# A change to a kernel

A Trainium2 kernel in raw Bass for eight cores. Each change is traced through the code before it is run; then its result is given, and at the end why.

## The inputs

From the reference program:

~~~python
kernel_name = 'mk_prb_d1_jaxref_2048_974eb0'
def setup_inputs(seed: int = 0):
    np.random.seed(seed)
    _w = jnp.asarray
    def _L0_attn_setup():
        import jax, jax.numpy as jnp
        import numpy as np
        NUM_HEADS = 16
        WINDOW = 128
        PERSIST = 16
        key = jax.random.key(seed)
        ks = jax.random.split(key, 6)
        B, S, D, L = (2, 2048, 2048, 512)
        sd = 1.0 / np.sqrt(D)
        sl = 1.0 / np.sqrt(L)
        return {'x': jax.random.normal(ks[0], (B, S, D), dtype=jnp.float32), 'Wq': jax.random.normal(ks[1], (D, D), dtype=jnp.float32) * sd, 'Wkv': jax.random.normal(ks[2], (D, L), dtype=jnp.float32) * sd, 'Wk': jax.random.normal(ks[3], (L, D), dtype=jnp.float32) * sl, 'Wv': jax.random.normal(ks[4], (L, D), dtype=jnp.float32) * sl, 'Wo': jax.random.normal(ks[5], (D, D), dtype=jnp.float32) * sd}
    _L0_attn_in = _L0_attn_setup()
    def _L0_ffn_setup():
        import jax, jax.numpy as jnp
        import numpy as np
        B, S, D, DFF = (4, 4096, 2048, 8192)
        CAPACITY_FACTOR = 0.5
        K = int(CAPACITY_FACTOR * S)
        key = jax.random.key(seed)
        ks = jax.random.split(key, 5)
        hidden_states = jax.random.normal(ks[0], (B, S, D), dtype=jnp.float32)
        router_weight = jax.random.normal(ks[1], (D,), dtype=jnp.float32) * 0.02
        router_bias = jnp.zeros((1,), dtype=jnp.float32)
        w1 = jax.random.normal(ks[2], (D, DFF), dtype=jnp.float32) * (1.0 / np.sqrt(D))
        b1 = jnp.zeros((DFF,), dtype=jnp.float32)
        w2 = jax.random.normal(ks[3], (DFF, D), dtype=jnp.float32) * (1.0 / np.sqrt(DFF))
        b2 = jnp.zeros((D,), dtype=jnp.float32)
        return {'hidden_states': hidden_states, 'router_weight': router_weight, 'router_bias': router_bias, 'w1': w1, 'b1': b1, 'w2': w2, 'b2': b2}
    _L0_ffn_in = _L0_ffn_setup()
    _d = {
        "L0_attn_x": _L0_attn_in["x"],
        "L0_attn_Wq": _L0_attn_in["Wq"],
        "L0_attn_Wkv": _L0_attn_in["Wkv"],
        "L0_attn_Wk": _L0_attn_in["Wk"],
        "L0_attn_Wv": _L0_attn_in["Wv"],
        "L0_attn_Wo": _L0_attn_in["Wo"],
        "L0_ffn_router_weight": _L0_ffn_in["router_weight"],
        "L0_ffn_router_bias": _L0_ffn_in["router_bias"],
        "L0_ffn_w1": _L0_ffn_in["w1"],
        "L0_ffn_b1": _L0_ffn_in["b1"],
        "L0_ffn_w2": _L0_ffn_in["w2"],
        "L0_ffn_b2": _L0_ffn_in["b2"],
    }
    _x0 = _d["L0_attn_x"]
    _d["L0_attn_x"] = jax.random.normal(jax.random.fold_in(jax.random.key(seed), 1), (16, 2048, 2048), dtype=_x0.dtype)
    del _x0
    return _d
~~~

## The kernel

This version passes the check below. Parts that the changes do not touch are left out, as marked.

~~~python
import numpy as np
import ml_dtypes
import concourse.bass as bass
import concourse.mybir as mybir
from concourse.bass_utils import run_bass_kernel_spmd
F32 = mybir.dt.float32
BF16 = mybir.dt.bfloat16
AF = mybir.ActivationFunctionType
ALU = mybir.AluOpType
AX = mybir.AxisListType
BF = ml_dtypes.bfloat16
NCORES = 8
BPC = 2
S = 2048
# ... lines 15 to 17 left out
H = 16
HD = 128
PER = 16
BLK = 512
NB = BPC * S // BLK
BPB = S // BLK
NS = BLK // 128
NIT = NS * H
N_IT = NB * NIT
FB = 1024
NFB = BPC * S // FB
FS = FB // 128
# ... lines 30 to 41 stand in the diff
    j = np.arange(256)[None, :]
    m[0, :, :256][(j >= 128) & (j <= 128 + r)] = 0.0
# ... lines 44 to 47 left out
class Plan:
    def __init__(self):
        self.units = []
        self.index = {}
        self.ring = []
        self.ring_end = []
        self.first_tile = {}
        self.parts = {}
# ... lines 56 to 61 stand in the diff
            self.transposes(0, u)
# ... lines 63 to 68 stand in the diff
        self.base = [(m, sl, pr) for m in range(NB - 1) for sl in range(4) for pr in range(2)]
        self.base += [(NB - 1, sl, pr) for pr in range(2) for sl in range(4)]
    def tiles(self, ids):
        n = len(self.ring)
        self.ring += ids
        self.ring_end += [None] * len(ids)
        return n
    def unit(self, key, engine, n=None):
        g = len(self.units)
        self.units.append(key)
        self.index[key] = g
        self.first_tile[g] = n
        self.n_evac[engine] += 1
# ... lines 82 to 113 stand in the diff
            todo.append((self.unit(key, engine, n), 0, 1))
        def halves(key, engine, n):
            g = self.unit(key, engine, n)
            todo.append((g, 0, 2))
            todo.append((g, 1, 2))
        def out(m, subs):
# ... lines 120 to 151 left out
        if 0 <= p < NB:
# ... lines 153 to 155 left out
            for part in todo:
                key = self.units[part[0]]
                c = cost[key[0]]
                first = 2 * H + 5 if key[:2] == ("wo", p) else 0
# ... lines 160 to 162 left out
        else:
            first = 0 if p < 0 else 4
# ... lines 165 to 174 left out
def build():
    nc = bass.Bass("TRN2", target_bir_lowering=False)
    P = Plan()
    U = P.index
# ... lines 179 to 185 left out
    rb_d = nc.dram_tensor("rb", [1], F32, kind="ExternalInput").ap()
    w1_d = nc.dram_tensor("w1", [Dm, DFF], F32, kind="ExternalInput").ap()
    b1_d = nc.dram_tensor("b1", [DFF], F32, kind="ExternalInput").ap()
    w2_d = nc.dram_tensor("w2", [DFF, Dm], F32, kind="ExternalInput").ap()
    b2_d = nc.dram_tensor("b2", [Dm], F32, kind="ExternalInput").ap()
# ... lines 191 to 196 stand in the diff
    masks_d = nc.inline_tensor(_build_masks(), "masks").ap()
    def tile_source(t):
        if t < T_WQ:
            w, r, c = wkv_d, t, 0
        elif t < T_WK:
            w, r, c = wq_d, (t - T_WQ) % 4, (t - T_WQ) // 4
        elif t < T_WV:
            w, r, c = wk_d, 0, t - T_WK
        elif t < T_WO:
            w, r, c = wv_d, 0, t - T_WV
        elif t < T_W1:
            w, r, c = wo_d, (t - T_WO) % 4, (t - T_WO) // 4
        elif t < T_W2:
            w, r, c = w1_d, (t - T_W1) % 4, (t - T_W1) // 4
        else:
            q, rest = (t - T_W2) // 16, (t - T_W2) % 16
            w, r, c = w2_d, q * 4 + rest % 4, rest // 4
        return w[r * 512:(r + 1) * 512,
                 c * 512:(c + 1) * 512].rearrange("(c p) n -> p c n", p=128)
    _BASE = 16512
    def A(name, shape, dtype, offset):
        return nc.alloc_sbuf_tensor_at(name, shape, dtype, offset=_BASE + offset)
    ring = [A("ring%d" % j, [128, 4, 512], BF16, 4096 * j) for j in range(RT)]
# ... lines 220 to 228 left out
    b2bc = A("b2bc", [128, 4, 512], BF16, o + 3072)
    s0c = A("s0c", [128, NB * NS], F32, o + 7168)
    s1c = A("s1c", [128, NB * NS], F32, o + 7296)
# ... lines 232 to 235 left out
    gcol = A("gcol", [128, NB * NS], F32, o + 7840)
# ... lines 237 to 246 left out
    o_acc, o_hT, o_xnT, o_ln = o, o + 65536, o + 98304, o + 131072
    acc = A("acc", [128, 4, FS, 512], F32, o_acc)
    hT = A("hT", [128, 16, FB], BF16, o_hT)
    xnT2 = A("xnT2", [128, 2, 16, BLK], BF16, o_xnT)
# ... lines 251 to 256 stand in the diff
    vbuf = A("vbuf", [128, KS, Dm], BF16, o_acc + 16384)
    base = [A("base%d" % j, [128, 2, 512], F32, o_acc + 40960 + 4096 * j)
            for j in range(RB)]
    kbuf = A("kbuf", [128, KS, H, 128], BF16, o_hT)
    kvlatT = A("kvlatT", [128, 4, BLK], BF16, o_hT + 24576)
# ... lines 262 to 267 left out
    def bank(g):
        if g < P.ffn_units:
            return ps_f[g % 8]
        return ps_d[(g - P.ffn_units) % 4]
    def sem(name):
        return nc.alloc_semaphore(name)
    d_id, d_b1, d_mask, d_small = sem("d_id"), sem("d_b1"), sem("d_mask"), sem("d_small")
    v_set, g_zero = sem("v_set"), sem("g_zero")
    lc_ring = [sem("lc_ring%d" % j) for j in range(RT)]
    st_ring = [sem("st_ring%d" % j) for j in range(RT)]
    l_ring = [sem("l_ring%d" % j) for j in range(RT)]
    c_att = sem("c_att")
    t_d, v_d, a_d = sem("t_d"), sem("v_d"), sem("a_d")
    l_x0 = [sem("l_x0_%d" % j) for j in range(FS)]
# ... lines 282 to 287 stand in the diff
    l_base = [sem("l_base%d" % j) for j in range(RB)]
    st_y = [sem("st_y%d" % j) for j in range(RB)]
    l_xnT = [sem("l_xnT%d" % j) for j in range(2)]
    v_per = sem("v_per")
    t_sc, v_msk, v_max, a_exp, v_inv, v_p = (sem("t_sc"), sem("v_msk"), sem("v_max"),
                                             sem("a_exp"), sem("v_inv"), sem("v_p"))
    t_pT, a_pT, t_av, a_av = sem("t_pT"), sem("a_pT"), sem("t_av"), sem("a_av")
    evac_sem = {"V": v_d, "A": a_d}
    def wait_evicted(e, key):
        engine, n = P.evacuated(key)
        e.wait_ge(evac_sem[engine], n)
# ... lines 299 to 302 left out
    def wait_tile(e, n):
        j = n % RT
        if n < N_FT:
            e.wait_ge(lc_ring[j], 16 * (n // RT + 1))
        else:
            e.wait_ge(l_ring[j], 16 * (n // RT + 1 - len(range(j, N_FT, RT))))
    def wait_stored(e, n):
        e.wait_ge(st_ring[n % RT], 16 * (n // RT + 1))
# ... lines 311 to 321 stand in the diff
        return n % KS
    def window(it):
        t = it // NIT % BPB * NS + it % NIT // H
        return t >= 1, t >= 2
    def columns(it):
        back, first = window(it)
        return slice(0 if back else 128, 272 if first else 256)
    def tensor_program(e):
        def chunk(n, c):
            return ring[(n + c // 4) % RT], c % 4
        def bank_free(g):
            if g >= P.ffn_units + 4:
                engine, n = P.evac[g - 4]
                e.wait_ge(evac_sem[engine], n)
            elif g >= P.ffn_units:
                wait_ffn_evicted(e, g - P.ffn_units)
            elif g >= 8:
                engine, n = P.evac[g - 8]
                e.wait_ge(evac_sem[engine], n)
        def setup():
# ... lines 342 to 344 left out
            e.transpose(as_bf(ps_f[U["rw",]])[:, 0:16], stg_bf[:],
                        id_bf[0:16, 0:16]).then_inc(t_d, 1)
            e.wait_ge(d_b1, 16)
            e.transpose(ps_f[U["b1",]][:, 0:64], stg_f32[:],
                        id_f32[0:64, 0:64]).then_inc(t_d, 1)
            e.matmul(ps_f[U["rb",]][:, 0:1], ones_row[:], rb_sb[:],
                     start=True, stop=True).then_inc(t_d, 1)
            for j in range(4):
                e.matmul(ps_f[U["b2", j]][:], ones_row[:],
                         b2stage[0:1, j * 512:(j + 1) * 512],
                         start=True, stop=True).then_inc(t_d, 1)
        def transposes(g):
            fb, u, hf = P.units[g][1:]
            bank_free(g)
            if fb == 0:
                e.wait_ge(a_xn, u + 1)
                src = xn0[u % 6]
            else:
                e.wait_ge(v_xn, (fb - 1) * FS + u + 1)
                src = xn[u % 2]
            for c in range(8):
                i = e.transpose(as_bf(bank(g))[:, c * 128:(c + 1) * 128],
                                src[:, hf * 8 + c, :], id_bf[:])
            i.then_inc(t_d, 1)
        def gate(g):
            hf = P.units[g][2]
# ... lines 371 to 376 stand in the diff
                                 xnT2[:, hf, c, s * 128:(s + 1) * 128],
                                 rwT[:, c:c + 1], start=(c == 0), stop=(c == 15))
            i.then_inc(t_d, 1)
        def ffn1(g):
            fb, q, j, half = P.units[g][1:]
# ... lines 382 to 389 stand in the diff
                    wait_tile(e, n + c // 4)
# ... lines 391 to 396 stand in the diff
            n = P.first_tile[g]
            bank_free(g)
            for c in range(16):
# ... lines 400 to 406 stand in the diff
            i.then_inc(t_d, 1)
        def dense(g, part, parts):
            key = P.units[g]
            kind, m = key[0], key[1]
            ps, n = bank(g), P.first_tile[g]
# ... lines 412 to 450 left out
            if part == parts - 1:
                i.then_inc(t_d, 1)
        def scores(it):
# ... lines 454 to 464 left out
            back, first = window(it)
            q = qT[m % 2][:, h, s * 128:(s + 1) * 128]
            a, b = slot_k(m * NS + s + KS - 1), slot_k(m * NS + s)
            ps = ps_s[b2]
# ... lines 469 to 479 left out
        def transpose_p(it):
# ... lines 481 to 486 left out
            back, first = window(it)
# ... lines 488 to 492 left out
        def attend(it):
# ... lines 494 to 503 left out
            back, first = window(it)
# ... lines 505 to 514 left out
        for g in range(U["b2", 3] + 1, P.ffn_units):
            kind = P.units[g][0]
            if kind == "tr":
                transposes(g)
            elif kind == "gate":
# ... lines 520 to 525 stand in the diff
            it = p * NIT + l
            if 0 <= it < N_IT and p >= 0:
# ... lines 528 to 534 left out
    def vector_program(e):
# ... lines 536 to 540 left out
        def norm_stats(fb, u):
            nonlocal n_bn
            if fb == 0:
                e.wait_ge(l_x0[u], 16)
            else:
                e.wait_ge(l_x[u % 2], 16 * ((fb - 1) * 4 + u // 2 + 1))
            for k in range(4):
                src = acc[:, k, u, :] if fb == 0 else xln[u % 2][:, k * 512:(k + 1) * 512]
                e.bn_stats(bnst[u % 2][:, k * 6:(k + 1) * 6], src).then_inc(v_bn, 1)
            n_bn += 4
        def norm_var(fb, u):
            i = fb * FS + u
            e.wait_ge(v_bn, n_bn)
            e.bn_aggr(mvar[u % 2][:], bnst[u % 2][:]).then_inc(v_mv, 1)
            e.wait_ge(v_mv, i + 1)
            e.tensor_scalar(vareps[:, i:i + 1], mvar[u % 2][:, 1:2], EPS, None,
                            ALU.add).then_inc(v_var, 1)
        def norm_coef(fb, u):
            i = fb * FS + u
            e.wait_ge(g_rstd, i + 1)
            e.tensor_scalar(s0c[:, i:i + 1], rstd[:, i:i + 1], 1.0, None,
                            ALU.add).then_inc(v_s, 1)
            e.scalar_tensor_tensor(s1c[:, i:i + 1], mvar[u % 2][:, 0:1], -1.0,
                                   rstd[:, i:i + 1], ALU.mult, ALU.mult).then_inc(v_s, 1)
        def norm_apply(fb, u):
            i = fb * FS + u
# ... lines 567 to 589 stand in the diff
                            ALU.add).then_inc(v_gate, 1)
# ... lines 591 to 611 stand in the diff
            if q == 0:
                e.wait_ge(v_b2, (fb * 4 + sl) * FS + s + 1)
            else:
                wait_evicted(e, ("f2", fb, q - 1, sl, s))
            e.wait_ge(t_d, g + 1)
            e.scalar_tensor_tensor(acc[:, sl, s, :], bank(g)[:], gcol[:, r:r + 1],
                                   acc[:, sl, s, :], ALU.mult, ALU.add).then_inc(v_d, 1)
        e.wait_ge(v_set, 2)
        for u in range(FS):
            norm_stats(0, u)
# ... lines 622 to 655 stand in the diff
            ps = bank(g)
            e.wait_ge(t_d, g + 1)
            if kind == "q":
                i = e.tensor_scalar(qT[m % 2][:, key[2], :], ps[:], SCALE, None, ALU.mult)
            elif kind == "v":
                t, s = key[2], key[3]
                if m == 0 and t == 0 and s == 0:
                    for sl in range(4):
                        e.wait_ge(st_acc[sl], 16 * NFB)
# ... lines 665 to 673 left out
            i.then_inc(v_d, 1)
# ... lines 675 to 681 left out
        def mask(it):
# ... lines 683 to 685 left out
            ps = ps_s[it % 2]
            e.wait_ge(t_sc, it + 1)
            e.tensor_tensor(ps[:, cols], ps[:, cols], masks_sb[:, min(t, 2), cols],
                            ALU.add).then_inc(v_msk, 1)
# ... lines 690 to 696 left out
        def normalize(it):
# ... lines 698 to 700 left out
            e.tensor_scalar(p, p, rinv[b4][:], None, ALU.mult).then_inc(v_p, 1)
        e.wait_ge(d_mask, 48)
        before = []
        for p, l in P.slots:
# ... lines 705 to 708 left out
            before = P.finished((p, l))
# ... lines 710 to 719 left out
    def scalar_program(e):
# ... lines 721 to 724 left out
        def setup():
            for key in [("rw",), ("b1",), ("rb",)] + [("b2", j) for j in range(4)]:
                ps = bank(U[key])
                e.wait_ge(t_d, U[key] + 1)
# ... lines 729 to 736 left out
                i.then_inc(a_d, 1)
        def apply_first(u):
            e.wait_ge(v_s, 2 * (u + 1))
            if u >= 6:
                e.wait_ge(t_d, U["tr", 0, u - 6, 1] + 1)
# ... lines 742 to 758 stand in the diff
            g = U["gate", fb, hf]
            r = fb * FS + hf * 4
            if fb == 0 and hf == 0:
                wait_evicted(e, ("rb",))
# ... lines 763 to 775 stand in the diff
            wait_evicted(e, ("tr", fb, hf * 4 + 3, 1))
            e.dma_start(out=xnT_d[fb * 2 + hf], in_=xnT2[:, hf, :, :]).then_inc(st_xnT, 16)
        setup()
# ... lines 779 to 819 stand in the diff
            ps = bank(g)
            e.wait_ge(t_d, g + 1)
            if kind == "kvl":
                i = e.copy(kvlatT[:, key[2], :], ps[:])
            elif kind == "k":
# ... lines 825 to 834 left out
            i.then_inc(a_d, 1)
# ... lines 836 to 846 left out
        def copy_pT(it):
# ... lines 848 to 850 left out
            back, first = window(it)
            cols = slice(0 if back else 128, 384 if first else 256)
            e.copy(pT_sb[it % 2][:, cols], as_bf(ps_p)[:, cols]).then_inc(a_pT, 1)
# ... lines 854 to 858 left out
        before = []
        for p, l in P.slots:
# ... lines 861 to 868 left out
            before = P.finished((p, l))
            if p >= 0 and 0 <= it < N_IT:
                exponent(it)
    def sync_program(e):
# ... lines 873 to 879 left out
                e.dma_start(out=stg_f32[:], in_=b1_d.rearrange("(p c) -> p c", c=128)
                            ).then_inc(d_b1, 16)
# ... lines 882 to 901 stand in the diff
                        if m >= 2:
                            e.wait_ge(t_d, U["q", m - 2, 15] + 1)
# ... lines 904 to 910 stand in the diff
        e.dma_start(out=stg_bf[:], in_=rw_d.rearrange("(p c) -> p c", c=128)
                    ).then_inc(d_small, 16)
        e.dma_start(out=rb_sb[:], in_=rb_d[None, :]).then_inc(d_small, 16)
        e.dma_start(out=b2stage[:], in_=b2_d[None, :]).then_inc(d_small, 16)
        def load_cast(n):
# ... lines 916 to 921 stand in the diff
            i = fb * FS + u
# ... lines 923 to 928 stand in the diff
        def load_acc(fb, sl):
            row = fb * FB
            e.wait_ge(st_acc[sl], 16 * fb)
            e.dma_start(out=acc[:, sl, :, :],
                        in_=x_d[row // S, row % S:row % S + FB, sl * 512:(sl + 1) * 512]
                        .rearrange("(s p) n -> p s n", p=128)).then_inc(l_acc[sl], 16)
# ... lines 935 to 939 left out
        for n in range(4, RT):
            load_cast(n)
        for u in range(4, FS):
            inverse_std(0, u)
        casts = iter(range(T_W1))
# ... lines 945 to 992 stand in the diff
            e.wait_ge(st_acc[sl], 16 * NFB)
        def load_base(n):
# ... lines 995 to 1000 left out
        def store_y(n):
            m, sl, pr = P.base[n]
            row = m * BLK + pr * 256
# ... lines 1004 to 1076 left out
~~~

## The check

Each version is built for the chip and then run in the instruction-level simulator with its race detector on. The run must end, and the outputs must be finite and agree with the reference within bounds. A version can fail by a data race, a semaphore race, a deadlock, NaN or inf, wrong values, a read of memory that it has not written, or a refusal by the build. The simulator fills memory that was never written with NaN and refuses most reads of bytes that still belong to an earlier tile. The race detector takes semaphore waits and drains, with what follows from them, as order. Queue order serves between TensorE's matmuls and transposes, except in the row-tile case below; on another engine it does not order a compute instruction's write after an earlier compute instruction's read, whatever the distance. It also counts as data races, when nothing orders them, two engines on one PSUM bank and 32-partition quadrant, reads included; two matmuls from different row tiles of one tiling mode into one bank and quadrant; and two Pool instructions in which different Q7 cores both read or both write the same 16 partitions, the cores being counted from each operand's start partition. A wait on an engine's compute instruction covers its earlier compute instructions. Most reads of SBUF or PSUM bytes last written under another tensor's name are refused, padding included.

## Change 1, to the kernel above

~~~diff
--- before.py
+++ after.py
@@ -30,12 +30,19 @@
 SCALE = float(1.0 / np.sqrt(HD))
 NEGBIG = -1.0e30
 EPS = 1e-5
-RT = 10
+RT = 8
 KS = 6
 RB = 6
 T_WKV, T_WQ, T_WK, T_WV, T_WO, T_W1, T_W2 = 0, 4, 20, 24, 28, 44, 108
 N_TILES = 172
 N_FT = N_TILES - T_W1
+T_S1 = N_TILES
+PRODUCTS = (1, 2, 4, 3, 5, 6, 7)
+SUMS = (1, 2, 5, 6, 7)
+LN_AT = (0, 3, 5, 8, 10, 13, 15, 18)
+TR_AT = tuple(i + 4 for i in LN_AT)
+GATE_AT = 26
+XB_AT = (24, 26, 28)
 def _build_masks():
     m = np.full((3, 128, 272), NEGBIG, dtype=np.float32)
     r = np.arange(128)[:, None]
@@ -56,6 +63,7 @@
         self.nslots = {}
         self.evac = []
         self.n_evac = {"V": 0, "A": 0}
+        self.gelu = {}
         for key in [("rw",), ("b1",), ("rb",)] + [("b2", j) for j in range(4)]:
             self.unit(key, "A")
         for u in range(4):
@@ -63,6 +71,7 @@
         for fb in range(NFB):
             self.ffn(fb)
         self.ffn_units = len(self.units)
+        self.ffn_tiles = len(self.ring)
         for p in range(-1, NB + 1):
             self.period(p)
         self.slots = [(p, l) for p in range(-1, NB + 1) for l in range(self.nslots[p])]
@@ -82,32 +91,51 @@
         self.evac.append((engine, self.n_evac[engine]))
         return g
     def transposes(self, fb, u):
-        self.unit(("tr", fb, u, 0), "V")
-        self.unit(("tr", fb, u, 1), "A" if fb == 0 else "V")
+        self.unit(("tr", fb, u, 0), "V" if fb == 0 else "A")
+        self.unit(("tr", fb, u, 1), "A")
     def ffn(self, fb):
         for q in range(4):
             for g in range(4):
-                n = self.tiles([T_W1 + (q * 4 + g) * 4 + r for r in range(4)])
-                first = q == 0 and g == 0
-                order = [(jj, half) for jj in range(4) for half in range(2)]
-                if first:
-                    order = [(jj, half) for half in range(2) for jj in range(4)]
-                for jj, half in order:
-                    self.unit(("f1", fb, q, g * 4 + jj, half), "A", n)
-                    if fb == 0 and first and half == 0:
-                        self.transposes(0, 4 + jj)
-                self.ring_end[n:n + 4] = [len(self.units)] * 4
-                if q == 0 and g == 1:
-                    self.unit(("gate", fb, 0), "A")
-                    self.unit(("gate", fb, 1), "A")
+                if fb == 0:
+                    self.group_first(q, g)
+                else:
+                    self.group(fb, q, g)
             for sl in range(4):
                 n = self.tiles([T_W2 + (q * 4 + sl) * 4 + r for r in range(4)])
                 for s in range(FS):
                     self.unit(("f2", fb, q, sl, s), "V", n)
                     i = sl * FS + s
-                    if q == 3 and fb + 1 < NFB and i % 3 == 2 and i // 3 < FS:
-                        self.transposes(fb + 1, i // 3)
+                    if q == 3 and fb + 1 < NFB:
+                        if i in TR_AT:
+                            self.transposes(fb + 1, TR_AT.index(i))
+                        if i == GATE_AT:
+                            self.unit(("gate", fb + 1, 0), "A")
+                            self.unit(("gate", fb + 1, 1), "A")
                 self.ring_end[n:n + 4] = [len(self.units)] * 4
+    def group_first(self, q, g):
+        n = self.tiles([T_W1 + (q * 4 + g) * 4 + r for r in range(4)])
+        first = q == 0 and g == 0
+        order = [(jj, half) for jj in range(4) for half in range(2)]
+        if first:
+            order = [(jj, half) for half in range(2) for jj in range(4)]
+        for jj, half in order:
+            self.unit(("f1", 0, q, g * 4 + jj, half), "A", n)
+            self.gelu[0, q, g * 4 + jj, half] = self.n_evac["A"]
+            if first and half == 0:
+                self.transposes(0, 4 + jj)
+        self.ring_end[n:n + 4] = [len(self.units)] * 4
+        if q == 0 and g == 1:
+            self.unit(("gate", 0, 0), "A")
+            self.unit(("gate", 0, 1), "A")
+    def group(self, fb, q, g):
+        n = self.tiles([T_S1 + (q * 4 + g) * 7 + k - 1 for k in PRODUCTS])
+        for jp in range(2):
+            for i, k in enumerate(PRODUCTS):
+                self.unit(("s1", fb, q, g, jp, k), "V", n + i)
+                self.ring_end[n + i] = len(self.units)
+            for row, half in ((1, 0), (0, 1), (1, 1), (0, 0)):
+                self.n_evac["A"] += 1
+                self.gelu[fb, q, g * 4 + row * 2 + jp, half] = self.n_evac["A"]
     def period(self, p):
         todo = []
         def whole(key, engine, n):
@@ -191,6 +219,7 @@
     y_d = nc.dram_tensor("y", [BPC, S, Dm], F32, kind="ExternalOutput").ap()
     wt_d = nc.dram_tensor("wt", [N_TILES, 128, 4, 512], BF16).ap()
     xnT_d = nc.dram_tensor("xnT_d", [NB, 128, 16, BLK], BF16).ap()
+    ws_d = nc.dram_tensor("ws", [16 * 7, 128, 8, 256], BF16).ap()
     acc_d = nc.dram_tensor("acc_d", [NFB, 4, 128, FS, 512], F32).ap()
     id_bf_d = nc.inline_tensor(np.eye(128, dtype=BF), "id_bf").ap()
     id_f32_d = nc.inline_tensor(np.eye(128, dtype=np.float32), "id_f32").ap()
@@ -251,6 +280,10 @@
     xln = [A("xln%d" % j, [128, Dm], F32, o_ln + 8192 * j) for j in range(2)]
     xn = [A("xn%d" % j, [128, 16, 128], BF16, o_ln + 16384 + 4096 * j) for j in range(2)]
     xn0 = [A("xn0_%d" % j, [128, 16, 128], BF16, o_ln + 4096 * j) for j in range(6)]
+    cmb = [A("cmb%d" % j, [128, 8, 256], BF16, o_ln + 24576 + 4096 * j) for j in range(2)]
+    tmp = [A("tmp%d" % j, [128, 512], F32, o_ln + 24576 + 2048 * j) for j in range(4)]
+    xb = {k: A("xb%d" % k, [128, 8, BLK], BF16, o_ln + 8192 * j)
+          for j, k in enumerate((1, 4, 3))}
     b2stage = A("b2stage", [1, Dm], BF16, o_hT + 28672)
     qT = [A("qT0", [128, H, BLK], BF16, o_ln), A("qT1", [128, H, BLK], BF16, o_acc)]
     vper = [A("vper%d" % j, [128, Dm], BF16, o_ln + 16384 + 4096 * j) for j in range(2)]
@@ -282,6 +315,8 @@
     l_x = [sem("l_x%d" % j) for j in range(2)]
     v_bn, v_mv, v_var, g_rstd = sem("v_bn"), sem("v_mv"), sem("v_var"), sem("g_rstd")
     v_s, a_xn, v_xn, st_xnT = sem("v_s"), sem("a_xn"), sem("v_xn"), sem("st_xnT")
+    v_cmb, st_cmb = sem("v_cmb"), [sem("st_cmb%d" % j) for j in range(2)]
+    v_xb, g_xb = sem("v_xb"), sem("g_xb")
     l_acc = [sem("l_acc%d" % j) for j in range(4)]
     st_acc = [sem("st_acc%d" % j) for j in range(4)]
     v_gate, v_ini, v_b2 = sem("v_gate"), sem("v_ini"), sem("v_b2")
@@ -311,11 +346,16 @@
     def x_rows(fb, u):
         row = fb * FB + u * 128
         return x_d[row // S, row % S:row % S + 128, :]
-    def var_unit(fb, u):
-        if u < 2:
-            return U["f1", fb - 1, 3, 0, 0]
-        i = 3 * u - 3
-        return U["f2", fb - 1, 3, i // FS, i % FS]
+    def blocks_of_w1(n):
+        return {(row, kk): [ring[(n + 2 * kk + r) % RT][:, :, row * 256:(row + 1) * 256]
+                            for r in range(2)]
+                for row in range(2) for kk in range(2)}
+    def block_of_xn(kk, half):
+        return xnT2[:, half, kk * 8:(kk + 1) * 8, :]
+    xn_operand = {1: xb[1][:], 2: block_of_xn(0, 0), 3: xb[3][:], 4: xb[4][:],
+                  5: block_of_xn(1, 1), 6: block_of_xn(0, 1), 7: block_of_xn(1, 0)}
+    def wait_hidden(e, fb, q, j, half):
+        e.wait_ge(a_d, P.gelu[fb, q, j, half])
     def base_n(m, sl, s):
         return P.base.index((m, sl, s // 2))
     def slot_k(n):
@@ -371,6 +411,8 @@
             bank_free(g)
             if g == U["gate", 0, 0]:
                 wait_evicted(e, ("rw",))
+            wait_evicted(e, ("tr", P.units[g][1], hf * 4 + 3, 0))
+            wait_evicted(e, ("tr", P.units[g][1], hf * 4 + 3, 1))
             for s in range(4):
                 for c in range(16):
                     i = e.matmul(bank(g)[:, s:s + 1],
@@ -382,8 +424,8 @@
             n = P.first_tile[g]
             bank_free(g)
             if q == 0 and j == 0:
-                wait_evicted(e, ("tr", fb, half * 4 + 3, 0))
-                wait_evicted(e, ("tr", fb, half * 4 + 3, 1))
+                wait_evicted(e, ("tr", 0, half * 4 + 3, 0))
+                wait_evicted(e, ("tr", 0, half * 4 + 3, 1))
             jj = j % 4
             for c in range(16):
                 if jj == 0 and half == 0 and c % 4 == 0:
@@ -391,6 +433,22 @@
                 w, cc = chunk(n, c)
                 i = e.matmul(bank(g)[:], w[:, cc, jj * 128:(jj + 1) * 128],
                              xnT2[:, half, c, :], start=(c == 0), stop=(c == 15))
+            i.then_inc(t_d, 1)
+        def product(g):
+            fb, q, g4, jp, k = P.units[g][1:]
+            n = P.first_tile[g]
+            bank_free(g)
+            if jp == 0:
+                wait_tile(e, n)
+            if q == 0 and g4 == 0 and jp == 0:
+                if k in (4, 3, 1):
+                    e.wait_ge(v_xb, 3 * (fb - 1) + (4, 3, 1).index(k) + 1)
+                elif k in (7, 6):
+                    e.wait_ge(g_xb, 2 * (fb - 1) + (7, 6).index(k) + 1)
+            w = ring[n % RT][:].rearrange("p a (b n) -> p (a b) n", n=256)
+            for c in range(8):
+                i = e.matmul(bank(g)[:], w[:, c, jp * 128:(jp + 1) * 128],
+                             xn_operand[k][:, c, :], start=(c == 0), stop=(c == 7))
             i.then_inc(t_d, 1)
         def ffn2(g):
             fb, q, sl, s = P.units[g][1:]
@@ -400,7 +458,7 @@
                 if s == 0 and c % 4 == 0:
                     wait_tile(e, n + c // 4)
                 if sl == 0 and s % 4 == 0:
-                    wait_evicted(e, ("f1", fb, q, c, s // 4))
+                    wait_hidden(e, fb, q, c, s // 4)
                 w, cc = chunk(n, c)
                 i = e.matmul(bank(g)[:], hT[:, c, s * 128:(s + 1) * 128], w[:, cc, :],
                              start=(c == 0), stop=(c == 15))
@@ -520,6 +578,8 @@
                 gate(g)
             elif kind == "f1":
                 ffn1(g)
+            elif kind == "s1":
+                product(g)
             else:
                 ffn2(g)
         for p, l in P.slots:
@@ -567,23 +627,18 @@
             e.wait_ge(v_s, 2 * (i + 1))
             if u >= 2:
                 e.wait_ge(t_d, U["tr", fb, u - 2, 1] + 1)
-            elif fb > 1:
-                e.wait_ge(t_d, U["tr", fb - 1, u + 6, 1] + 1)
             else:
-                e.wait_ge(t_d, U["tr", 0, 7, 1] + 1)
+                e.wait_ge(t_d, U["f2", fb - 1, 3, 0, 0])
             e.tensor_scalar(xn[u % 2][:], xln[u % 2][:].rearrange("p (c n) -> p c n", n=128),
                             rstd[:, i:i + 1], s1c[:, i:i + 1], ALU.mult,
                             ALU.add).then_inc(v_xn, 1)
-        def evict_tr(fb, u, hf):
-            g = U["tr", fb, u, hf]
-            if u == 0 and hf == 0 and fb > 0:
-                e.wait_ge(st_xnT, 32 * fb)
+        def evict_tr(u):
+            g = U["tr", 0, u, 0]
             e.wait_ge(t_d, g + 1)
-            e.tensor_copy(xnT2[:, u // 4, hf * 8:(hf + 1) * 8,
-                               u % 4 * 128:(u % 4 + 1) * 128],
+            e.tensor_copy(xnT2[:, u // 4, 0:8, u % 4 * 128:(u % 4 + 1) * 128],
                           as_bf(bank(g)).rearrange("p (c n) -> p c n", n=128)
                           ).then_inc(v_d, 1)
-        def init_acc(fb):
+        def open_gate(fb):
             r0 = fb * FS
             wait_evicted(e, ("gate", fb, 1))
             e.tensor_scalar(gcol[:, r0:r0 + FS], tgate[:, r0:r0 + FS], 0.5, 0.5, ALU.mult,
@@ -591,21 +646,80 @@
             if fb == 0:
                 e.wait_ge(a_xn, FS)
                 wait_evicted(e, ("b2", 3))
-            for sl in range(4):
-                if fb > 0:
-                    e.wait_ge(l_acc[sl], 16 * fb)
-                e.wait_ge(v_s, 2 * FS * (fb + 1))
-                for s in range(FS):
-                    e.tensor_scalar(acc[:, sl, s, :], acc[:, sl, s, :],
-                                    s0c[:, r0 + s:r0 + s + 1], s1c[:, r0 + s:r0 + s + 1],
-                                    ALU.mult, ALU.add).then_inc(v_ini, 1)
-                if sl == 0:
-                    e.wait_ge(v_gate, fb + 1)
-                for s in range(FS):
-                    e.wait_ge(v_ini, (fb * 4 + sl) * FS + s + 1)
-                    e.scalar_tensor_tensor(acc[:, sl, s, :], b2bc[:, sl, :],
-                                           gcol[:, r0 + s:r0 + s + 1], acc[:, sl, s, :],
-                                           ALU.mult, ALU.add).then_inc(v_b2, 1)
+            e.wait_ge(v_gate, fb + 1)
+            e.wait_ge(v_s, 2 * FS * (fb + 1))
+        def init_acc(fb, sl, subs):
+            r0 = fb * FS
+            if fb > 0:
+                e.wait_ge(l_acc[sl], 16 * fb)
+            for s in subs:
+                e.tensor_scalar(acc[:, sl, s, :], acc[:, sl, s, :],
+                                s0c[:, r0 + s:r0 + s + 1], s1c[:, r0 + s:r0 + s + 1],
+                                ALU.mult, ALU.add).then_inc(v_ini, 1)
+            for s in subs:
+                e.wait_ge(v_ini, (fb * 4 + sl) * FS + s + 1)
+                e.scalar_tensor_tensor(acc[:, sl, s, :], b2bc[:, sl, :],
+                                       gcol[:, r0 + s:r0 + s + 1], acc[:, sl, s, :],
+                                       ALU.mult, ALU.add).then_inc(v_b2, 1)
+        def sum_w1(q, g4):
+            n = P.first_tile[U["f1", 0, q, g4 * 4, 0]]
+            blk = blocks_of_w1(n)
+            for r in range(4):
+                wait_tile(e, n + r)
+            pairs = {1: ((0, 0), (1, 1), ALU.add), 2: ((1, 0), (1, 1), ALU.add),
+                     5: ((0, 0), (0, 1), ALU.add), 6: ((1, 0), (0, 0), ALU.subtract),
+                     7: ((0, 1), (1, 1), ALU.subtract)}
+            for i, k in enumerate(SUMS):
+                x = (q * 4 + g4) * 5 + i
+                if x >= 2:
+                    e.wait_ge(st_cmb[x % 2], 16 * (x // 2))
+                first, second, op = pairs[k]
+                e.tensor_tensor(cmb[x % 2][:, 0:4, :], blk[first][0], blk[second][0], op)
+                e.tensor_tensor(cmb[x % 2][:, 4:8, :], blk[first][1], blk[second][1],
+                                op).then_inc(v_cmb, 1)
+        def sum_xn(k, fb):
+            if k == 4:
+                wait_evicted(e, ("tr", fb, FS - 1, 1))
+                e.tensor_tensor(xb[4][:], block_of_xn(1, 0), block_of_xn(0, 0),
+                                ALU.subtract).then_inc(v_xb, 1)
+            elif k == 3:
+                e.tensor_tensor(xb[3][:], block_of_xn(0, 1), block_of_xn(1, 1),
+                                ALU.subtract).then_inc(v_xb, 1)
+            else:
+                e.tensor_tensor(xb[1][:], block_of_xn(0, 0), block_of_xn(1, 1),
+                                ALU.add).then_inc(v_xb, 1)
+        def combine(fb, q, g4, jp):
+            ps = {k: bank(U["s1", fb, q, g4, jp, k])[:] for k in PRODUCTS}
+            c21, c12, c22, c11 = [t[:] for t in tmp]
+            def wait_product(k):
+                e.wait_ge(t_d, U["s1", fb, q, g4, jp, k] + 1)
+            def wait_free(row, half):
+                step = ((fb * 4 + q) * 4 + g4) * 2 + jp - 1
+                if step >= 32:
+                    j = step // 2 % 4 * 4 + row * 2 + step % 2
+                    wait_hidden(e, step // 32, step // 8 % 4, j, half)
+            if (q, g4, jp) == (0, 0, 0) and fb == 1:
+                for j in range(2):
+                    e.wait_ge(st_cmb[j], 16 * 40)
+            wait_product(4)
+            wait_free(1, 0)
+            e.tensor_tensor(c21, ps[2], ps[4], ALU.add)
+            wait_free(1, 1)
+            e.tensor_tensor(c22, ps[1], ps[2], ALU.subtract)
+            wait_free(0, 0)
+            e.tensor_tensor(c11, ps[1], ps[4], ALU.add).then_inc(v_d, 3)
+            wait_product(5)
+            wait_free(0, 1)
+            e.tensor_tensor(c12, ps[3], ps[5], ALU.add)
+            wait_evicted(e, ("s1", fb, q, g4, jp, 4))
+            e.tensor_tensor(c22, c22, ps[3], ALU.add).then_inc(v_d, 1)
+            e.tensor_tensor(c11, c11, ps[5], ALU.subtract).then_inc(v_d, 1)
+            wait_product(6)
+            wait_evicted(e, ("s1", fb, q, g4, jp, 3))
+            e.tensor_tensor(c22, c22, ps[6], ALU.add).then_inc(v_d, 1)
+            wait_product(7)
+            wait_evicted(e, ("s1", fb, q, g4, jp, 5))
+            e.tensor_tensor(c11, c11, ps[7], ALU.add).then_inc(v_d, 1)
         def add_ffn2(fb, q, sl, s):
             g = U["f2", fb, q, sl, s]
             r = fb * FS + s
@@ -622,34 +736,38 @@
             norm_var(0, u)
             norm_coef(0, u)
             if u >= 1:
-                evict_tr(0, u - 1, 0)
-        evict_tr(0, FS - 1, 0)
-        init_acc(0)
+                evict_tr(u - 1)
+        evict_tr(FS - 1)
         for fb in range(NFB):
             for q in range(4):
-                after = q == 3 and fb + 1 < NFB
-                for u in range(2 if after else 0):
-                    norm_stats(fb + 1, u)
-                    norm_var(fb + 1, u)
-                    norm_coef(fb + 1, u)
-                    norm_apply(fb + 1, u)
+                if fb == 0:
+                    for g4 in range(4):
+                        sum_w1(q, g4)
+                        if q == 0 and g4 == 2:
+                            open_gate(0)
+                        if q == 0 and g4 >= 2:
+                            for sl in (g4 * 2 - 4, g4 * 2 - 3):
+                                init_acc(0, sl, range(FS))
+                else:
+                    for step in range(8):
+                        combine(fb, q, step // 2, step % 2)
+                        if q == 0:
+                            if step == 0:
+                                open_gate(fb)
+                            init_acc(fb, step // 2, range(step % 2 * 4, step % 2 * 4 + 4))
                 for i in range(4 * FS):
                     add_ffn2(fb, q, i // FS, i % FS)
-                    if not after:
+                    if q < 3 or fb + 1 == NFB:
                         continue
-                    if i % 3 == 2 and i // 3 < FS:
-                        evict_tr(fb + 1, i // 3, 0)
-                        evict_tr(fb + 1, i // 3, 1)
-                    for u in range(2, FS):
-                        if i == 3 * u - 4:
+                    for u in range(FS):
+                        if i == LN_AT[u]:
                             norm_stats(fb + 1, u)
-                        if i == 3 * u - 3:
                             norm_var(fb + 1, u)
-                        if i == 3 * u - 2:
+                        if i == LN_AT[u] + 1:
                             norm_coef(fb + 1, u)
                             norm_apply(fb + 1, u)
-            if fb + 1 < NFB:
-                init_acc(fb + 1)
+                    if i in XB_AT:
+                        sum_xn((4, 3, 1)[XB_AT.index(i)], fb + 1)
         def evict(g):
             key = P.units[g]
             kind, m = key[0], key[1]
@@ -742,17 +860,21 @@
             e.activation(out=xn0[u % 6][:].rearrange("p (a c) n -> p a (c n)", a=4),
                          in_=acc[:, :, u, :], func=AF.Identity, bias=s1c[:, u:u + 1],
                          scale=rstd[:, u:u + 1]).then_inc(a_xn, 1)
-        def evict_tr(u):
-            g = U["tr", 0, u, 1]
+        def evict_tr(fb, u, hf):
+            g = U["tr", fb, u, hf]
+            if u == 0 and hf == 0:
+                e.wait_ge(st_xnT, 32 * fb)
             e.wait_ge(t_d, g + 1)
-            e.copy(xnT2[:, u // 4, 8:16, u % 4 * 128:(u % 4 + 1) * 128],
+            e.copy(xnT2[:, u // 4, hf * 8:(hf + 1) * 8, u % 4 * 128:(u % 4 + 1) * 128],
                    as_bf(bank(g)).rearrange("p (c n) -> p c n", n=128)).then_inc(a_d, 1)
-        def gelu(fb, q, j, half):
-            g = U["f1", fb, q, j, half]
-            if fb == 0 and q == 0 and j == 0 and half == 0:
-                wait_evicted(e, ("b1",))
-            e.wait_ge(t_d, g + 1)
-            e.activation(out=hT[:, j, half * 512:(half + 1) * 512], in_=bank(g)[:],
+        def gelu(fb, q, j, half, in_=None):
+            if fb == 0:
+                g = U["f1", fb, q, j, half]
+                if q == 0 and j == 0 and half == 0:
+                    wait_evicted(e, ("b1",))
+                e.wait_ge(t_d, g + 1)
+                in_ = bank(g)[:]
+            e.activation(out=hT[:, j, half * 512:(half + 1) * 512], in_=in_,
                          func=AF.Gelu_apprx_tanh,
                          bias=b1T[:, q * 16 + j:q * 16 + j + 1]).then_inc(a_d, 1)
         def tanh_gate(fb, hf):
@@ -763,13 +885,15 @@
             e.wait_ge(t_d, g + 1)
             e.activation(out=tgate[:, r:r + 4], in_=bank(g)[:, 0:4], func=AF.Tanh,
                          bias=rbh[:], scale=0.5).then_inc(a_d, 1)
+        def gelus(fb, q, g4, jp):
+            for t, (row, half, k) in enumerate(((1, 0, 4), (0, 1, 3), (1, 1, 6), (0, 0, 7))):
+                wait_evicted(e, ("s1", fb, q, g4, jp, k))
+                gelu(fb, q, g4 * 4 + row * 2 + jp, half, tmp[t][:])
         def load_x(fb, u):
             if u >= 2:
                 e.wait_ge(v_xn, (fb - 1) * FS + u - 1)
-            elif fb > 1:
-                e.wait_ge(v_xn, (fb - 2) * FS + u + 7)
             else:
-                e.wait_ge(t_d, U["tr", 0, 7, 1] + 1)
+                e.wait_ge(t_d, U["f2", fb - 1, 3, 0, 0])
             e.dma_start(out=xln[u % 2][:], in_=x_rows(fb, u)).then_inc(l_x[u % 2], 16)
         def store_xnT(fb, hf):
             wait_evicted(e, ("tr", fb, hf * 4 + 3, 0))
@@ -779,41 +903,41 @@
         apply_first(0)
         for u in range(1, 5):
             apply_first(u)
-            evict_tr(u - 1)
+            evict_tr(0, u - 1, 1)
         for jj in range(4):
             gelu(0, 0, jj, 0)
             if jj < 3:
                 apply_first(5 + jj)
-            evict_tr(4 + jj)
+            evict_tr(0, 4 + jj, 1)
         for jj in range(4):
             gelu(0, 0, jj, 1)
         store_xnT(0, 0)
         store_xnT(0, 1)
         for fb in range(NFB):
             for q in range(4):
-                if q == 3 and fb + 1 < NFB:
-                    load_x(fb + 1, 0)
-                    load_x(fb + 1, 1)
                 for g in range(4):
-                    if q == 0 and g == 0:
-                        if fb > 0:
-                            for half in range(2):
-                                for jj in range(4):
-                                    gelu(fb, 0, jj, half)
-                        continue
-                    for jj in range(4):
-                        gelu(fb, q, g * 4 + jj, 0)
-                        gelu(fb, q, g * 4 + jj, 1)
-                    if q == 0 and g == 1:
-                        tanh_gate(fb, 0)
-                        tanh_gate(fb, 1)
-                if q == 3 and fb + 1 < NFB:
-                    for u in range(2, 6):
-                        load_x(fb + 1, u)
-                    store_xnT(fb + 1, 0)
-                    load_x(fb + 1, 6)
-                    load_x(fb + 1, 7)
-                    store_xnT(fb + 1, 1)
+                    if fb > 0:
+                        gelus(fb, q, g, 0)
+                        gelus(fb, q, g, 1)
+                    elif q > 0 or g > 0:
+                        for jj in range(4):
+                            gelu(0, q, g * 4 + jj, 0)
+                            gelu(0, q, g * 4 + jj, 1)
+                    if fb == 0 and q == 0 and g == 1:
+                        tanh_gate(0, 0)
+                        tanh_gate(0, 1)
+            if fb + 1 < NFB:
+                load_x(fb + 1, 0)
+                load_x(fb + 1, 1)
+                for u in range(FS):
+                    if u + 2 < FS:
+                        load_x(fb + 1, u + 2)
+                    evict_tr(fb + 1, u, 0)
+                    evict_tr(fb + 1, u, 1)
+                    if u % 4 == 3:
+                        store_xnT(fb + 1, u // 4)
+                tanh_gate(fb + 1, 0)
+                tanh_gate(fb + 1, 1)
         def evict(g):
             key = P.units[g]
             kind, m = key[0], key[1]
@@ -882,20 +1006,37 @@
         for i in range(3):
             e.dma_start(out=masks_sb[:, i, :], in_=masks_d[i]).then_inc(d_mask, 16)
         for n in range(N_FT):
+            t = P.ring[n]
             wait_tile(e, n)
-            e.dma_start(out=wt_d[P.ring[n]], in_=ring[n % RT][:]).then_inc(st_ring[n % RT], 16)
+            if t >= T_W2:
+                e.dma_start(out=wt_d[t], in_=ring[n % RT][:]).then_inc(st_ring[n % RT], 16)
+                continue
+            group, r = (t - T_W1) // 4, (t - T_W1) % 4
+            row = r // 2
+            k = 3 if row == 0 else 4
+            e.dma_start(out=ws_d[group * 7 + k - 1][:, r % 2 * 4:r % 2 * 4 + 4, :],
+                        in_=ring[n % RT][:, :, row * 256:(row + 1) * 256]
+                        ).then_inc(st_ring[n % RT], 16)
+            for i in range(5 if r == 3 else 0):
+                x = group * 5 + i
+                e.wait_ge(v_cmb, x + 1)
+                e.dma_start(out=ws_d[group * 7 + SUMS[i] - 1],
+                            in_=cmb[x % 2][:]).then_inc(st_cmb[x % 2], 16)
         n_kvl = 0
         for n in range(N_FT, len(P.ring)):
             t = P.ring[n]
             if n - RT < N_FT:
                 wait_stored(e, n - RT)
             e.wait_ge(t_d, P.ring_end[n - RT])
-            if n < 2 * N_FT:
-                wait_stored(e, n - N_FT)
-            if n == NFB * N_FT:
+            if n == N_FT:
+                for j in range(2):
+                    e.wait_ge(st_cmb[j], 16 * 40)
+                for j in range(RT):
+                    wait_stored(e, N_FT - RT + j)
+            if n == P.ffn_tiles:
                 e.wait_ge(c_att, 16 * T_W1)
                 e.wait_ge(st_xnT, 16 * NB)
-                e.wait_ge(t_d, U["f1", NFB - 1, 3, 15, 1] + 1)
+                e.wait_ge(t_d, U["f2", NFB - 1, 3, 0, 0])
             if t == T_WKV:
                 for m in range(NB):
                     if m == 0 and n_kvl == 0 or m == n_kvl + 1:
@@ -904,7 +1045,11 @@
                         e.dma_start(out=xnT[m % 2][:],
                                     in_=xnT_d[m]).then_inc(l_xnT[m % 2], 16)
                 n_kvl += 1
-            e.dma_start(out=ring[n % RT][:], in_=wt_d[t]).then_inc(l_ring[n % RT], 16)
+            if t >= T_S1:
+                e.dma_start(out=ring[n % RT][:].rearrange("p a (b n) -> p (a b) n", n=256),
+                            in_=ws_d[t - T_S1]).then_inc(l_ring[n % RT], 16)
+            else:
+                e.dma_start(out=ring[n % RT][:], in_=wt_d[t]).then_inc(l_ring[n % RT], 16)
         for j in range(RB):
             e.wait_ge(st_y[j], 16 * len(range(j, len(P.base), RB)))
     def gpsimd_program(e):
@@ -916,6 +1061,8 @@
             if n >= RT:
                 e.wait_ge(t_d, P.ring_end[n - RT])
                 wait_stored(e, n - RT)
+                if P.ring[n - RT] < T_W2:
+                    e.wait_ge(v_cmb, ((P.ring[n - RT] - T_W1) // 4 + 1) * 5)
             e.dma_start(out=ring[n % RT][:],
                         in_=tile_source(P.ring[n])).then_inc(lc_ring[n % RT], 16)
         def inverse_std(fb, u):
@@ -923,6 +1070,17 @@
             e.wait_ge(v_var, i + 1)
             e.tensor_tensor(rstd[:, i:i + 1], vareps[:, i:i + 1], mhalf[:],
                             ALU.pow).then_inc(g_rstd, 1)
+        def sum_xn(k, fb):
+            if k == 7:
+                e.wait_ge(t_d, U["gate", fb, 1] + 1)
+                e.wait_ge(st_xnT, 32 * (fb + 1))
+                e.wait_ge(v_xb, 3 * (fb - 1) + 1)
+                e.tensor_tensor(block_of_xn(1, 0), block_of_xn(1, 0), block_of_xn(1, 1),
+                                ALU.add).then_inc(g_xb, 1)
+            else:
+                e.wait_ge(v_xb, 3 * (fb - 1) + 2)
+                e.tensor_tensor(block_of_xn(0, 1), block_of_xn(0, 1), block_of_xn(0, 0),
+                                ALU.add).then_inc(g_xb, 1)
         def store_acc(fb, sl):
             wait_evicted(e, ("f2", fb, 3, sl, FS - 1))
             e.dma_start(out=acc_d[fb, sl], in_=acc[:, sl, :, :]).then_inc(st_acc[sl], 16)
@@ -945,48 +1103,41 @@
         for fb in range(NFB):
             last = fb + 1 == NFB
             n = RT
-            for q in range(3):
-                for i in range(8):
-                    if fb == 0:
-                        while n < min((q * 8 + i + 1) * 4 + RT, 12 * 8 + RT + 4):
-                            load_cast(n)
-                            n += 1
-                    elif fb < 3 and (q, i) < (2, 6):
-                        e.wait_ge(t_d, U["f1", fb, q, i * 4, 0] + 1 if i < 4
-                                  else U["f2", fb, q, i - 4, 0] + 1)
-                        t = next(casts)
-                        e.dma_start(out=wt_d[t], in_=tile_source(t)).then_inc(c_att, 16)
             def casts_of(rows):
                 nonlocal n
                 while fb == 0 and n < rows:
                     load_cast(n)
                     n += 1
-            casts_of(110)
-            if not last:
-                inverse_std(fb + 1, 0)
-                inverse_std(fb + 1, 1)
-            casts_of(122)
-            if not last:
-                inverse_std(fb + 1, 2)
-                inverse_std(fb + 1, 3)
+            for q in range(3):
+                for i in range(8):
+                    casts_of((q * 8 + i + 1) * 4 + RT)
+                    if fb in (1, 2) and (q, i) < (2, 6):
+                        e.wait_ge(t_d, U["s1", fb, q, i, 0, 1] + 1 if i < 4
+                                  else U["f2", fb, q, i - 4, 0] + 1)
+                        t = next(casts)
+                        e.dma_start(out=wt_d[t], in_=tile_source(t)).then_inc(c_att, 16)
+            casts_of(120)
+            if last:
+                for sl in range(4):
+                    store_acc(fb, sl)
+                continue
+            for u in range(3):
+                inverse_std(fb + 1, u)
             store_acc(fb, 0)
-            casts_of(126)
-            if not last:
-                inverse_std(fb + 1, 4)
-                inverse_std(fb + 1, 5)
+            casts_of(124)
+            for u in range(3, 7):
+                inverse_std(fb + 1, u)
             store_acc(fb, 1)
-            casts_of(N_FT)
-            if not last:
-                inverse_std(fb + 1, 6)
-                inverse_std(fb + 1, 7)
-                load_acc(fb + 1, 0)
+            casts_of(128)
+            inverse_std(fb + 1, 7)
+            load_acc(fb + 1, 0)
             store_acc(fb, 2)
-            if not last:
-                load_acc(fb + 1, 1)
+            load_acc(fb + 1, 1)
+            sum_xn(7, fb + 1)
+            sum_xn(6, fb + 1)
             store_acc(fb, 3)
-            if not last:
-                load_acc(fb + 1, 2)
-                load_acc(fb + 1, 3)
+            load_acc(fb + 1, 2)
+            load_acc(fb + 1, 3)
         for b in range(BPC):
             e.memset(vper[b][:], 0.0).then_inc(g_zero, 1)
         for sl in range(4):
~~~

### Trace

1. The hunks in order.
- Constants: `RT` 10→8, plus `T_S1`, `PRODUCTS`, `SUMS`, `LN_AT`, `TR_AT`, `GATE_AT` and `XB_AT`.
- `Plan`: `gelu` counts, `ffn_tiles`, units `("s1",fb,q,g,jp,k)` on V, and transposes of fb>0 moved to A.
- DRAM `ws_d`. SBUF `cmb`, `tmp` and `xb` at `o_ln`. Semaphores `v_cmb`, `st_cmb`, `v_xb` and `g_xb`.
- Helpers: `blocks_of_w1`, `xn_operand` and `wait_hidden`.
- TensorE: `product`, and new waits in `gate` and `ffn2`.
- VectorE: `sum_w1`, `sum_xn`, `combine`, and a split `open_gate`/`init_acc`.
- ScalarE: `gelus` from `tmp`, and all `evict_tr` of fb>0.
- Sync: stores to `ws_d`, and loads of s1 tiles.
- Pool: `sum_xn(7)`, `sum_xn(6)`, and a new cast schedule.

2. Algebra. Calling the weight block `(row, kk)` A and the activation block `(kk, half)` B, `pairs` gives 1: A00+A11, 2: A10+A11, 5: A00+A01, 6: A10−A00, 7: A01−A11. Sync stores tiles r=0,1, columns 0–255, as k=3 (A00), and r=2,3, columns 256–511, as k=4 (A11). `xb` holds 1: B00+B11, 4: B10−B00, 3: B01−B11. Pool makes B10+B11 for 7 and B01+B00 for 6. `combine` forms c21=2+4, c12=3+5, c22=1−2+3+6 and c11=1+4−5+7. This is Strassen's scheme, correct as arithmetic.

3. Counts in `combine`. With a evictions before a step, units 1,2,4,3,5,6,7 are a+1 to a+7. The third op carries `.then_inc(v_d, 3)`, giving a+3, which covers 1, 2 and 4. Then c22+=ps3 gives a+4, c11−=ps5 a+5, c22+=ps6 a+6 and c11+=ps7 a+7. c12 has no increment but precedes a+4, and its gelu waits for k=3. The read-modify-writes wait a+3, a+4 and a+5, so each same-engine dependency has a semaphore. Banks: ps3 is last read at a+4 and ps5 at a+5, which `bank_free` of g−8 matches.

4. Is `tmp` overwritten before its gelu has read it? At step 32 (fb 1, first trip) `step` is 31, so no hidden wait is made; instead `st_cmb[j]` is awaited to 16*40. x runs 0..79, 40 stores on each, so that is exact. On the next trip `step`=32, j=row*2, matching the gelu of jp=0. ScalarE's order (1,0),(0,1),(1,1),(0,0) equals `group`'s order. Closed.

5. `hT` reuse. A gelu no longer waits on t_d itself, but waits v_d of its product, and VectorE waited `U["s1",…,4]+1`, beyond the prior q's f2 units. Closed.

6. `xb` over `xln`/`xn`. xb[4] is written at i=24 after `("tr",fb,7,1)` is evicted; that transpose waited v_xn of u=7, so xln reads are complete and xn has been read. All three are written whole before TensorE waits `v_xb`. For the next block `load_x` waits `U["f2",fb-1,3,0,0]`, past every product. Closed.

7. Pool in-place sums. k=7 waits the gate, st_xnT and v_xb=3(fb−1)+1, after xb[4] has read B10. k=6 waits +2, after xb[3] has read B01. xb[1] reads only B00 and B11, which Pool never writes. The products wait `g_xb`. Closed.

8. Ring with 8 slots in fb 0. `load_cast(8)` waits ring_end[0], store 0 and v_cmb≥5. VectorE reaches `sum_w1(0,0)` after `evict_tr(7)`, whose inputs need only tiles 0–3. Tile 9 needs the same five sums. Reusing the slots of the last W1 group of q=3 (index 15) needs v_cmb=80. Sync stores `cmb` after tile r=3, and VectorE waits `st_cmb` for x−2 only. No cycle. At n=128 sync waits both `st_cmb` at 640 and the stores of tiles 120–127, so `ws_d` is complete before it is read.

9. In s1 groups seven tiles are resident in eight slots. `ring_end` is overwritten at jp=1, so tile n+8 waits for the second use. The first tile of the next group takes the free slot, and the others follow the jp=1 products. No circular wait.

10. Norm schedule, q=3 of fb 0. VectorE at i=0 waits `l_x`; ScalarE issues `load_x` once t_d reaches the f2 unit. u=2: coefficients at i=6, `inverse_std(2)` precedes `store_acc(0)`. u=3: coefficients at i=9; Pool needs only f2 up to i=7, then tiles 120–123, whose slots free with sl=0 and transposes 0 and 1. u=1 was applied at i=4. u=7: i=19 needs tiles up to 123 loaded, and `casts_of(128)` waits ring_end[116..119], the end of sl=1 at i=15 with transposes through u=4 (TR_AT 14), applied at i=11. No cycle.

11. Operand legality. `cmb` sums: two bf16 SBUF inputs on VectorE, full partitions. Pool sums: SBUF only. `product`: lhsT 128×128, rhs 128×512, one bank. `gelu` reads fp32 `tmp`. `combine` is different: `ps = {k: bank(...)[:] ...}` are PSUM access patterns, and
`e.tensor_tensor(c21, ps[2], ps[4], ALU.add)`
has both tensor inputs in PSUM. So do c22 (`ps[1], ps[2]`), c11 (`ps[1], ps[4]`) and c12 (`ps[3], ps[5]`). The later ops pair SBUF `tmp` with one PSUM bank and are fine.

12. Can another reading save these four? The Trainium skill's page "PSUM — Partial Sum Buffer" says that a VectorE instruction may take at most one tensor input from PSUM; with two, the chip reads the second as zeros without an error. Neither exception (pointer scalars, the match-value pairs) applies to `tensor_tensor`. The older mask op `tensor_tensor(ps, ps, masks_sb)` has only one PSUM input, so this form is new among the printed lines. If the kernel were built and ran as the chip does, c21 would be product 2 alone and c12 product 3 alone: finite, wrong values for fb≥1. If the build checks operands, it stops first. Whether it checks is not stated.

13. SBUF space. `cmb` and `tmp` end at o_ln+32768, where `xn` ended at o_ln+24576: 8192 bytes more. `RT` 10→8 frees 2×4096 = 8192. Balanced, if the omitted offsets follow `RT`.

14. Weighing. Order, counts, ring and algebra close. The one fault is certain on every schedule: four VectorE instructions per `combine` with two PSUM tensor inputs. It is a static operand violation, so a refusal by the build would be met before any value; wrong values are the second possibility if nothing refuses it. The forecast is a refusal at build.

Verdict before the run: the build refuses it (chance of passing: 12 in 100).

### Result

The version was refused by the build.

~~~text
AssertionError: tensor_tensor: in0 and in1 cannot both be in PSUM; an instruction reads at most one non-scalar input from PSUM (copy one to SBUF first)
  line 1169, in build: @block.vector
  line 1171, in _: vector_program(e)
  line 753, in vector_program: combine(fb, q, step // 2, step % 2)
  line 706, in combine: e.tensor_tensor(c21, ps[2], ps[4], ALU.add)
~~~

## Trying a fix

Step 11 found this fault: the refused `e.tensor_tensor(c21, ps[2], ps[4], ALU.add)` is the first of its four pairs with both inputs in PSUM. The later three need the same cure: one operand must first reach SBUF, with waits.

~~~diff
--- before.py
+++ after.py
@@ -704,14 +704,20 @@
             wait_product(4)
             wait_free(1, 0)
-            e.tensor_tensor(c21, ps[2], ps[4], ALU.add)
+            e.tensor_copy(c21, ps[2])
             wait_free(1, 1)
-            e.tensor_tensor(c22, ps[1], ps[2], ALU.subtract)
+            e.tensor_copy(c22, ps[1])
             wait_free(0, 0)
-            e.tensor_tensor(c11, ps[1], ps[4], ALU.add).then_inc(v_d, 3)
+            e.tensor_copy(c11, ps[1]).then_inc(v_d, 1)
+            wait_evicted(e, ("s1", fb, q, g4, jp, 1))
+            e.tensor_tensor(c22, c22, ps[2], ALU.subtract).then_inc(v_d, 1)
+            e.tensor_tensor(c21, c21, ps[4], ALU.add)
+            e.tensor_tensor(c11, c11, ps[4], ALU.add).then_inc(v_d, 1)
             wait_product(5)
             wait_free(0, 1)
-            e.tensor_tensor(c12, ps[3], ps[5], ALU.add)
+            e.tensor_copy(c12, ps[3])
             wait_evicted(e, ("s1", fb, q, g4, jp, 4))
             e.tensor_tensor(c22, c22, ps[3], ALU.add).then_inc(v_d, 1)
+            wait_evicted(e, ("s1", fb, q, g4, jp, 3))
+            e.tensor_tensor(c12, c12, ps[5], ALU.add)
             e.tensor_tensor(c11, c11, ps[5], ALU.subtract).then_inc(v_d, 1)
             wait_product(6)
@@ -887,5 +893,5 @@
                          bias=rbh[:], scale=0.5).then_inc(a_d, 1)
         def gelus(fb, q, g4, jp):
-            for t, (row, half, k) in enumerate(((1, 0, 4), (0, 1, 3), (1, 1, 6), (0, 0, 7))):
+            for t, (row, half, k) in enumerate(((1, 0, 4), (0, 1, 5), (1, 1, 6), (0, 0, 7))):
                 wait_evicted(e, ("s1", fb, q, g4, jp, k))
                 gelu(fb, q, g4 * 4 + row * 2 + jp, half, tmp[t][:])
~~~

Each `combine` operation now has at most one PSUM input. The `v_d` total stays seven: bank 1 is released by the copies, bank 2 by the subtraction and bank 4 by `c11`. In-place updates wait for their copies, and the `c12` gelu waits for product 5. No space is added. The remaining risk is a fault that the refusal hid: a race in the new overlays, a read across names, or rounding of the bf16 sums beyond the bounds. Chance of passing: 68 in 100.

The patched version passed the check.

The patched version passed, so the operand pairs are cured with `combine` still summing seven products, and nothing that the refusal hid failed the check; it was not run on a chip. It gives up the direct two-bank sums: `combine` has four more VectorE copies, two more waits, and the `c12` gelu now waits for the count of product 5 instead of 3. No other printed place needs mending.

## Why change 1 failed

The rule is that of the Trainium skill's page "PSUM — Partial Sum Buffer": a VectorE instruction takes at most one tensor input from PSUM. Before the change the printed VectorE operations that read a bank, such as the one in `add_ffn2` and the mask sum, paired it with an SBUF tensor or took it alone. Strassen's sums are the first to pair two banks, so one product of each pair has to reach SBUF first, with a semaphore wait before the sum that reads or rewrites the copy.

On a chip. The build refuses this version, so no program exists and nothing reaches a chip.

The trace in hindsight. The forecast was right. Step 11 decided it, by listing the four operations whose two tensor inputs are both banks. The result settles the doubt left in step 12, whether the build checks operands: it does. Step 13 rested on left-out offsets, as it says. Steps 3 to 10 describe orders and counts that this version never got to run; the patched version keeps the ring, `hT`, `xb`, the norm schedule and the `tmp` waits of step 4. Of step 3 it keeps the seven counts per `combine`, but spreads the first three over separate operations and has the c12 gelu wait for a+5 instead of a+4. The trace named no second fault, and the run showed none.

To carry over. When a change adds VectorE operations that combine matmul results straight from PSUM, list the memory of both tensor inputs of each one: at most one may be in PSUM, and the other must first be copied to SBUF.
